# A change to a kernel

A Trainium2 kernel in raw Bass. Each change is traced through the code before it is run; then its result is given, and at the end why.

## The inputs

From the reference program:

~~~python
kernel_name = 'mk_conv_attn_hybrid_d2_conv_nhwc768_r4_8cf580'
~~~

The reference program's inputs, by name, type and shape:

~~~text
x: float32 [4, 16, 16, 192]
L0_conv_in_proj_w: float32 [192, 192]
L0_conv_conv_w: float32 [96, 1, 3, 3]
L0_conv_conv_b: float32 [96]
L0_conv_x_proj_w: float32 [4, 44, 96]
L0_conv_dt_projs_w: float32 [4, 96, 12]
L0_conv_dt_projs_b: float32 [4, 96]
L0_conv_A_logs: float32 [384, 16]
L0_conv_Ds: float32 [384]
L0_conv_out_norm_g: float32 [96]
L0_conv_out_norm_b: float32 [96]
L0_conv_out_proj_w: float32 [192, 96]
L1_attn_w_qkv: float32 [576, 192]
L1_attn_b_qkv: float32 [576]
L1_attn_w_proj: float32 [192, 192]
L1_attn_b_proj: float32 [192]
L1_attn_projection: float32 [64, 16]
L1_ffn_Wq: float32 [192, 192]
L1_ffn_bq: float32 [192]
L1_ffn_Wk: float32 [192, 192]
L1_ffn_bk: float32 [192]
L1_ffn_Wv: float32 [192, 192]
L1_ffn_bv: float32 [192]
L1_ffn_Wr: float32 [192, 12]
L1_ffn_br: float32 [12]
L1_ffn_Wo: float32 [192, 192]
L1_ffn_bo: float32 [192]
L1_ffn_ln_g: float32 [192]
L1_ffn_ln_b: float32 [192]
~~~

## The kernel

This version passes the check below. Parts that the changes do not touch are left out, as marked.

~~~python
from contextlib import ExitStack
import concourse.bass as bass
from concourse import mybir
F32 = mybir.dt.float32
BF16 = mybir.dt.bfloat16
ALU = mybir.AluOpType
ACT = mybir.ActivationFunctionType
AX_X = mybir.AxisListType.X
P = 128
IMAGES, SIDE, CH = 4, 16, 192
L = SIDE * SIDE
HALVES = 2
IMG = IMAGES // HALVES
TOK = IMG * L
TILES = TOK // P
CK = CH // 2
DI, NS, RANK, DIRS = 96, 16, 12, 4
GRP = P // NS
UNITS = DI // GRP
CHUNK = 32
CHUNKS = DI // CHUNK
PER_CHUNK = CHUNK // GRP
XROWS = RANK + 2 * NS
GN_SIZE = CH // 32
HEADS, HD, FEAT, TOPK = 12, 16, 64, 6
HPC = CK // HD
PAIRS = HEADS // 2
KERNEL_EPS = 0.001
PER_ROUND = TOPK // 2
RING = 3
SLOTS = 3
STATE_SLOTS = 4
Y_LAG = 3
SOFTPLUS_LINEAR = 40.0
SERIES_BELOW = 0.0025
LAG = 1
PRE_RAW, PRE_CLIP, PRE_EXP, PRE_SERIES, PRE_LN = -1, 0, 1, 2, 2
PRE_MAX, PRE_MAX_SERIES, PRE_INP = 3, 4, 4
PRE_HI, PRE_REST, PRE_MID, PRE_LO = (5, 5), (6, 7), (7, 8), (8, 8)
LOG_MAX = 82.0
CONST2 = 3 + 1 + HPC + TOPK
ONES = 9
BEHIND = (0, 0, 0, 6)
FIRST_STEP = 4
ADD_Y = 3
ACC_ROWS = IMG * (SIDE + 2) - 2
SCANS = HALVES * DIRS
SLOT_COUNT = SCANS * UNITS
FINAL_RING = 8
ATTN_STEPS = (["yT", "yn", "gT", "o", "tn", "tT", "q0", "q1", "q2", "kv00", "kv01", "kv10", "kv11", "cx", "at", "aT",
               "p", "un", "hT", "lg", "cr"])
HEAD_STEPS = ["s0", "t0", "s1", "w0", "t1", "w1"]
FFN_STEPS = ["wqk", "wv", "fq", "fk", "fv"] + HEAD_STEPS + ["fo", "rn"]
WEIGHT_STEPS = (["w_out", "w_pbd"] + [f"w_qk{i}{rc}{c}" for i in range(2) for rc in range(2) for c in range(2)]
                + ["w_v", "w_proj", "w_f0", "w_f1", "w_f2"])
PE_COST = {"q0": 2.4, "q1": 2.4, "q2": 2.4, "kv00": 2.3, "kv01": 2.3, "kv10": 2.3, "kv11": 2.3, "cx": 3, "at": 3.5, "wqk": 2,
           "wv": 2, "fq": 2.4, "fk": 1.6, "fv": 2, "o": 3, "p": 3, "lg": 4, "s0": 2.5, "s1": 2.5, "t0": 2.5, "t1": 2.5}
PE_COST_ELSE = 1.5
PE_ROOM = 4.0
FRONT_BESIDE = ((1, "xh"), (8, "conv0"), (16, "conv1"), (19, "silu"), (21, "z"))
WEIGHTS_FIRST = 14
UNITS_AFTER = {step: 1 for step in ("q0", "q1", "q2", "kv00", "kv01", "kv10", "wqk", "wv", "fq", "fk")}
UNITS_AFTER_ELSE = 2
NO_PRODUCT = {"yn", "tn", "un", "rn", "conv0", "conv1", "silu"}
def side_work():
    beside = [[] for _ in range(SLOT_COUNT)]
    for at, step in FRONT_BESIDE:
        beside[at].append((step, 1))
    for i, step in enumerate(WEIGHT_STEPS):
        beside[WEIGHTS_FIRST + 2 * i].append((step, 0))
    steps = ATTN_STEPS + FFN_STEPS
    done, ready = [0, 0], [DIRS * UNITS + FIRST_STEP, DIRS * UNITS + FIRST_STEP + 1]
    for u in range(DIRS * UNITS, SLOT_COUNT):
        held = 0.0
        for n in (0, 1):
            if ready[n] > u or done[n] >= (len(steps) if n == 0 else done[0]):
                continue
            step = steps[done[n]]
            if step in HEAD_STEPS and n % IMG:
                continue
            if held and held + PE_COST.get(step, PE_COST_ELSE) > PE_ROOM:
                continue
            held += PE_COST.get(step, PE_COST_ELSE)
            beside[u].append((step, n))
            done[n] += 1
            ready[n] = u + UNITS_AFTER.get(step, UNITS_AFTER_ELSE)
    at = {step: i for i, step in enumerate(steps)}
    done += [0, 0]
    rest = []
    while min(done) < len(steps):
        for n in range(IMAGES):
            if done[n] == len(steps) or (n and done[n - 1] < min(len(steps), done[n] + 1 + BEHIND[n])):
                continue
            if n >= IMG and (done[n] == at["tT"] and done[n - IMG] <= at["fv"] or done[n] == at["un"] and done[n - IMG] <= at["fo"]):
                continue
            rest.append((steps[done[n]], n))
            done[n] += 1
    return beside, rest
def products(step, n):
    if step in NO_PRODUCT:
        return []
    if step in WEIGHT_STEPS:
        return [step]
    if step in HEAD_STEPS:
        heads = range(int(step[1]), TOPK, 2)
        return {"s": [f"s{n}{j}" for j in heads], "t": [f"pt{n}{j}" for j in heads], "w": [f"pv{n}"] * (step == "w0")}[step[0]]
    return [f"{step}_{n}"]
def preparing(u, at):
    n = (u - at) // UNITS + 1
    if u == 0 and at < 0:
        return 1
    return n if (u - at) % UNITS == 0 and 1 <= n < SCANS and (at >= 0 or n > 1) else None
def ring_plan():
    beside, rest = side_work()
    names = ["w_in", "gm0", "w_xp", "w_dt", "gv0", "w_alog", "xh0_0", "xh1_0", "w_fold", "gm1", "z_0", "gv1", "d0"]
    for u in range(SLOT_COUNT):
        if preparing(u, PRE_RAW):
            names.append(f"d{preparing(u, PRE_RAW)}")
        for item in beside[u]:
            names += products(*item)
    early = len(names)
    for item in rest:
        names += products(*item)
    plan, held = {}, [0] * FINAL_RING
    for i, name in enumerate(names):
        at = i % RING if i < early else (i - early) % FINAL_RING
        plan[name] = (i, at, held[at])
        held[at] += 1
    return plan
def hybrid_kernel(nc, x, in_proj_w, conv_w, conv_b, x_proj_w, dt_w, dt_b, A_logs, Ds, norm_g, norm_b, out_proj_w,
                  w_qkv, b_qkv, w_proj, b_proj, projection, Wq, bq, Wk, bk, Wv, bv, Wr, br, Wo, bo, ln_g, ln_b, out):
    ring = ring_plan()
    x_d = x.rearrange("b h w c -> (b h w) c").rearrange("(t p) c -> p t c", p=P)
    out_d = out.rearrange("b h w c -> (b h w) c").rearrange("(t p) c -> p t c", p=P)
    with ExitStack() as ctx:
        ctx.enter_context(nc.allow_non_contiguous_dma(reason="small parameter vectors"))
        def sb(name, shape, dt=F32):
            return ctx.enter_context(nc.sbuf_tensor(name, shape, dt))
        def shared(name, *tenants):
            def words(shape, dt):
                n = 1
                for d in shape[1:]:
                    n *= d
                return n * (2 if dt == BF16 else 4) // 4
            room = sb(name, [P, max(sum(words(*t) for t in tenant) for tenant in tenants)])
            views = []
            for tenant in tenants:
                at = 0
                for shape, dt in tenant:
                    ap = room[0:shape[0], at:at + words(shape, dt)]
                    at += words(shape, dt)
                    if dt == BF16:
                        ap = ap.bitcast(BF16)
                    dims = "abcde"[:len(shape) - 1]
                    if len(dims) > 1:
                        ap = ap.rearrange(f"p ({' '.join(dims)}) -> p {' '.join(dims)}",
                                          **{d: shape[1 + i] for i, d in enumerate(dims)})
                    views.append(ap)
            return views
        def sem(name):
            return ctx.enter_context(nc.semaphore(name))
        step_bc = [ctx.enter_context(nc.psum_tensor(f"step_bc{i}", [P, TOK], F32)) for i in range(2)]
        inp_bc = [ctx.enter_context(nc.psum_tensor(f"inp_bc{i}", [P, TOK], F32)) for i in range(2)]
        y_acc = ctx.enter_context(nc.psum_tensor("y_acc", [P, TOK], F32))
        banks = [ctx.enter_context(nc.psum_tensor(f"ring{i}", [P, TOK], F32)) for i in range(RING)]
        banks += step_bc + inp_bc + [y_acc]
        def bank(name):
            return banks[ring[name][1]]
        x_tok = sb("x_tok", [P, HALVES * TILES, CH])
        cw = sb("cw", [DI, 9])
        cb = sb("cb", [DI, 2])
        dtb = sb("dtb", [DI, DIRS])
        dsk = sb("dsk", [DI, DIRS])
        gb = sb("gb", [P, 3, CH])
        proj = sb("proj", [FEAT, HD])
        wr = sb("wr", [CK + 1, 2, HEADS])
        wo = sb("wo", [CK, 2, CH])
        ident = sb("ident", [P, P])
        avg6 = sb("avg6", [CK, CK])
        band = sb("band", [P, 2 * DI - GRP])
        spread = sb("spread", [DI, PER_CHUNK, P], BF16)
        dmatch = sb("dmatch", [CK, HD])
        tri = sb("tri", [1, HEADS, HEADS])
        slot_no = sb("slot_no", [CK, TOPK])
        neg_half = sb("neg_half", [P, 8])
        a_log = sb("a_log", [P, DIRS * UNITS])
        a_neg = sb("a_neg", [P, DIRS * UNITS])
        outT = sb("outT", [DI, CH])
        dsum = sb("dsum", [DI, 1])
        qw = sb("qw", [CK + 1, 2, HEADS * FEAT])
        kvw = sb("kvw", [CK + 1, 2, 2, HPC * FEAT + CK])
        pjT = sb("pjT", [CK + 1, 2, CH])
        fT = sb("fT", [CK, 3, 2, CH + 1])
        qkvw, pjw, fw, kp = shared("room_a", [([CK, 6, CH + 1], F32), ([CK, 2, CH + 1], F32), ([CK, 3, 2, CH], F32)],
                                   [([P, TILES, HEADS * FEAT], F32)])
        xnT, irep, prep, pmask, qp = shared(
            "room_b", [([CK, 2, HALVES * TOK], F32), ([FEAT, HPC, FEAT], F32), ([FEAT, HPC, HD], F32), ([CK, HPC, FEAT], F32)],
            [([P, PAIRS, TOK], F32)])
        valr = sb("valr", [1, IMG, 3 * HEADS, HD])
        acc, opw, hn = shared("room_e", [([DI, ACC_ROWS, SIDE], F32), ([CK, 2, DI], F32)], [([P, TILES, CH], F32)])
        inT, dtT, yn, gt, eq = shared("room_f", [([CK, 2, CH], F32), ([RANK, DIRS, DI], F32)],
                                      [([P, TILES, DI], F32), ([1, HEADS, HEADS], F32), ([1, HEADS, HEADS], F32)])
        inw, xpw, dtw, alog, ze, tn = shared("room_h", [([DI, 2, CH], F32), ([XROWS, DIRS, DI], F32), ([DI, DIRS, RANK], F32),
                                                        ([DIRS * UNITS, P], F32)], [([P, TILES, DI], F32)],
                                             [([P, TILES, CH], F32)])
        sg, gT = shared("room_i", [([DI, TOK], F32)], [([DI, TOK], F32)])
        stack, prob1, probT1 = shared("room_s", [([DI, 2, CHUNKS, 2 * TOK], BF16)],
                                      [([P, PER_ROUND, 2, L], F32), ([P, PER_ROUND, 2, L], F32)])
        prob = [sb("prob0", [P, PER_ROUND, 2, L]), prob1]
        probT = [sb("probT0", [P, PER_ROUND, 2, L]), probT1]
        fq = [sb("fq0", [CK, 2, L])]
        fk = [sb(f"fk{i}", [CK, L]) for i in range(IMG)]
        fv = [sb(f"fv{i}", [P, 2, TOPK, 2 * HD]) for i in range(IMG)]
        wsv = [sb(f"wsv{i}", [CK + 1, 2, CK]) for i in range(IMG)]
        wos = [sb(f"wos{i}", [CK + 1, CH]) for i in range(IMG)]
        xpad, wsel1 = shared("room_w", [([DI, IMG, SIDE + 2, SIDE + 2], F32)], [([CK + 1, 2, 3, CK], F32)])
        wsel = [sb("wsel0", [CK + 1, 2, 3, CK]), wsel1]
        pbd, cT0 = shared("room_j", [([CK, HPC * FEAT], F32)], [([CK + 1, L], F32)])
        cT = [cT0, sb("cT1", [CK + 1, L])]
        b_rep = sb("b_rep", [P, 2, TOK])
        c_rep = sb("c_rep", [P, 2, TOK])
        pre_w = sb("pre_w", [DI, DIRS, DI + 2 * NS])
        bc = sb("bc", [P, TOK])
        spl = sb("spl", [DI, TOK])
        spe = sb("spe", [DI, TOK])
        sps = sb("sps", [DI, TOK])
        step2 = sb("step2", [DI, 2, TOK])
        hi = sb("hi", [DI, 2, TOK], BF16)
        mid = sb("mid", [DI, 2, TOK], BF16)
        lo = sb("lo", [DI, 2, TOK], BF16)
        sel_m = sb("sel_m", [CK, IMG, 2, TOPK, HD])
        sel_u = sb("sel_u", [CK, IMG, 2, TOPK, HD])
        (xs_room,) = shared("room_g", [([P, HALVES, DIRS, TOK], F32)])
        xs = xs_room[0:DI]
        later = xs_room[:, 0, 1:DIRS, :].rearrange("p k t -> p (k t)")
        fq.append(xs_room[0:CK, 0, 0, :].rearrange("p (c l) -> p c l", c=2))
        n = TILES * CH
        ao = later[:, 0:n].rearrange("p (t c) -> p t c", t=TILES)
        res = later[:, n:2 * n].rearrange("p (t c) -> p t c", t=TILES)
        conv_out = [acc[:, b * (SIDE + 2):b * (SIDE + 2) + SIDE, :].rearrange("p y x -> p (y x)") for b in range(IMG)]
        gst = sb("gst", [CK, 2 * IMAGES, 6])
        gmv = sb("gmv", [CK, 2 * IMAGES, 2])
        gdv = sb("gdv", [CK, 2 * IMAGES])
        gmean = sb("gmean", [CK, 2 * IMAGES])
        gva = sb("gva", [CK, 2 * IMAGES])
        gve = sb("gve", [CK, 2 * IMAGES])
        gsq = sb("gsq", [CK, 2 * IMAGES])
        grs = sb("grs", [CK, 2 * IMAGES])
        gbi = sb("gbi", [CK, 2 * IMAGES])
        z = sb("z", [P, HALVES, TILES, DI])
        decay = sb("decay", [P, SLOTS, IMG, L])
        state = sb("state", [P, STATE_SLOTS, TOK])
        outp = sb("outp", [P, SLOTS, TOK])
        y_sum = sb("y_sum", [DI, TOK])
        mst = sb("mst", [P, 4, TILES, 6])
        mv = sb("mv", [P, 4, TILES, 2])
        rs = sb("rs", [P, 4, TILES])
        tT = sb("tT", [CK + 1, 2, TOK])
        aT = hT = tT
        v1 = sb("v1", [P, TILES, HEADS, HD + 1])
        cbd = sb("cbd", [P, IMG, PAIRS, 2 * (HD + 1)])
        arec = sb("arec", [P, TILES, HEADS])
        rin = sb("rin", [CK + 1, 2, IMG])
        lg = sb("lg", [1, IMG, HEADS])
        rank = sb("rank", [1, IMG, HEADS])
        val = sb("val", [1, IMG, 3, HEADS])
        msum = sb("msum", [1, IMG, HEADS])
        col = sb("col", [CK, 3, 2, IMG])
        hot = sb("hot", [CK, 2, 2, IMG, TOPK])
        nmax = [sb(f"nmax{i}", [P, PER_ROUND, 2]) for i in range(2)]
        nmaxs = [sb(f"nmaxs{i}", [P, PER_ROUND, 2]) for i in range(2)]
        psum_row = [sb(f"psum_row{i}", [P, PER_ROUND, 2]) for i in range(2)]
        prec = [sb(f"prec{i}", [P, PER_ROUND, 2]) for i in range(2)]
        gn_banks = [step_bc[0], step_bc[1], inp_bc[0], inp_bc[1]]
        S = {n: sem("s_" + n) for n in (
            "w_in w_op w_xp w_alog w_small w_gb w_qkv w_proj w_ffn w_wo w_bo zeroed const const2 ones ident filled repl small neg_a "
            "gn_turned gn_stats gn_dev gn_var gn_eps gn_rsqrt gn_bias xn padded z_kept gate_e gate_s conv conv_e xs0 xs "
            "a_exp raw b_there c_there sp_t sp_s sp_l sp_max sp_in sp_exp sp_ln step hi rest mid lo bc_step bc_inp decay drive state outp y_mm y_ev y_part "
            "stat_y agg_y eps_y rsqrt_y norm_y gate stat_t agg_t eps_t rsqrt_t norm_t ctx_lo a_rec att "
            "stat_u agg_u eps_u rsqrt_u norm_u router_in logit_eq rank slot_of vals val_rows hot sel "
            "stat_r agg_r eps_r rsqrt_r norm_r wsel_zero fin"
        ).split()}
        S["outd"] = [sem(f"s_outd{b}") for b in range(IMG)]
        S["stack"] = [sem(f"s_stack{j}") for j in range(CHUNKS)]
        S["x"] = [sem(f"s_x{h}") for h in range(HALVES)]
        for n in ("key", "prob_max", "prob_bias", "prob", "prob_rec", "prob_divided", "weighed"):
            S[n] = [sem(f"s_{n}{i}") for i in range(2)]
        free = [sem(f"s_free{i}") for i in range(FINAL_RING)]
        beside, rest = side_work()
        def fetched(eng, name):
            eng.wait_ge(S["filled"], ring[name][0] + 1)
        def reuse(eng, name):
            _, at, held = ring[name]
            if held:
                eng.wait_ge(free[at], held)
        def taken(eng, name):
            eng.wait_ge(freed(name), ring[name][2] + 1)
        def freed(name):
            return free[ring[name][1]]
        def round_of(n, j):
            return n // IMG * 2 + j % 2, j // 2, n // IMG * TOPK + j % 2 * PER_ROUND + j // 2
        def round_before(n, j):
            return (n, j - 1) if j % 2 else (n - IMG, j + 1) if n >= IMG else None
        def key_count(n, step):
            return 4 * (n // IMG) + 2 * int(step[2]) + int(step[3]) + 1
        block = ctx.enter_context(nc.Block())
        @block.sync
        def _(sp):
            for h in range(HALVES):
                sp.dma_start(x_tok[:, h * TILES:(h + 1) * TILES, :], x_d[:, h * TILES:(h + 1) * TILES, :]).then_inc(S["x"][h], 16)
            sp.dma_start(inw[:], in_proj_w.rearrange("(o p) c -> p o c", p=DI)).then_inc(S["w_in"], 16)
            sp.dma_start(xpw[:], x_proj_w.rearrange("k r c -> r k c")).then_inc(S["w_xp"], 16)
# ... lines 313 to 336 left out
            def repeat(n, at, dst, gone, there):
                if n >= 2:
                    sp.wait_ge(S[gone], UNITS * (n - 1))
                for c in range(GRP):
                    sp.dma_start(dst[c * NS:(c + 1) * NS, n % 2, :], bc[at:at + NS, :]).then_inc(S[there], 16)
            for n in range(SCANS):
                taken(sp, f"d{n}")
                repeat(n, DI, b_rep, "drive", "b_there")
                if n > 0:
                    repeat(n, DI + NS, c_rep, "outp", "c_there")
                if n >= 2:
                    sp.wait_ge(S["bc_inp"], UNITS * (n - 1))
                for j in range(CHUNKS):
                    for part, (src, s) in enumerate(((hi, "hi"), (mid, "mid"), (lo, "lo"))):
                        sp.wait_ge(S[s], 2 * (n + 1))
                        sp.dma_start(stack[CHUNK * part:CHUNK * (part + 1), n % 2, j, :],
                                     src[CHUNK * j:CHUNK * (j + 1), :, :]).then_inc(S["stack"][j], 16)
                    if n == 0 and j == 0:
                        repeat(n, DI + NS, c_rep, "outp", "c_there")
            for n in range(IMAGES):
# ... lines 357 to 362 left out
        def _(pool):
# ... lines 364 to 392 left out
            def inv_sqrt(dst, src, ready, count, done):
                pool.wait_ge(S[ready], count)
                g.tensor_tensor(dst, src, neg_half[0:dst.shape[0], 0:dst.shape[1]], ALU.pow).then_inc(S[done], 1)
# ... lines 396 to 412 left out
            def orders(h):
                pool.wait_ge(S["xs0"], IMG * (h + 1))
                grid = xs[:, h, 0, :].rearrange("p (b y x) -> p b x y", b=IMG, x=SIDE)
                rows = xs[:, h, 0, :].rearrange("p (b l) -> p b l", b=IMG)
                for b in range(IMG):
                    g.tensor_copy(xs[:, h, 1, b * L:(b + 1) * L].rearrange("p (x y) -> p x y", x=SIDE),
                                  grid[:, b, :, :]).then_inc(S["xs"], 1)
                g.tensor_copy(xs[:, h, 2, :].rearrange("p (b l) -> p b l", b=IMG), rows[:, :, ::-1]).then_inc(S["xs"], 1)
                for b in range(IMG):
                    g.tensor_copy(xs[:, h, 3, b * L:(b + 1) * L].rearrange("p (x y) -> p x y", x=SIDE),
                                  grid[:, b, ::-1, ::-1]).then_inc(S["xs"], 1)
            def series(n):
                pool.wait_ge(S["sp_exp"], n + 1)
                pool.wait_ge(S["sp_max"], n)
                g.tensor_scalar(sps[:], spe[:], -0.5, 1.0, ALU.mult, ALU.add).then_inc(S["sp_t"], 1)
                pool.wait_ge(S["sp_t"], n + 1)
                g.tensor_tensor(sps[:], sps[:], spe[:], ALU.mult).then_inc(S["sp_s"], 1)
            def left_of_mid(n, i):
                pool.wait_ge(S["mid"], 2 * n + i + 1)
                g.tensor_tensor(lo[:, i, :], step2[:, i, :], mid[:, i, :], ALU.subtract).then_inc(S["lo"], 1)
            def weigh(u):
                n, g12 = u // UNITS, u % UNITS
                if g12 == 0:
                    pool.wait_ge(S["c_there"], 16 * GRP * (n + 1))
                pool.wait_ge(S["state"], u + 1)
                if u >= SLOTS:
                    pool.wait_ge(S["y_mm"], u - SLOTS + 1)
                g.tensor_tensor(outp[:, u % SLOTS, :], state[:, u % STATE_SLOTS, :], c_rep[:, n % 2, :],
                                ALU.mult).then_inc(S["outp"], 1)
# ... lines 442 to 456 left out
            for u in range(SLOT_COUNT):
                if u > 0:
                    weigh(u - 1)
                if preparing(u, PRE_SERIES):
                    series(preparing(u, PRE_SERIES))
                for i in range(2):
                    if preparing(u, PRE_LO[i]):
                        left_of_mid(preparing(u, PRE_LO[i]), i)
                for item in beside[u - LAG] if u >= LAG else []:
                    side(*item)
            weigh(SLOT_COUNT - 1)
# ... lines 468 to 472 left out
        def _(act):
            a = nc.scalar
            def evac(name, *copies):
                fetched(act, name)
                for dst, src in copies:
                    ins = a.copy(dst, src)
                ins.then_inc(freed(name), 1)
# ... lines 480 to 484 left out
            def group_normed(h, b):
                for c in range(2):
                    s = 4 * h + 2 * c + b
                    a.activation(xnT[:, c, h * TOK + b * L:h * TOK + (b + 1) * L],
                                 gn_banks[2 * h + c][0:CK, b * L:(b + 1) * L],
                                 ACT.Identity, bias=gbi[:, s:s + 1], scale=grs[:, s:s + 1]).then_inc(S["xn"], 1)
# ... lines 491 to 537 left out
            def weights(step):
                if step == "w_out":
                    evac("w_out", (outT[:], bank("w_out")[0:DI, 0:CH]))
                elif step[:4] == "w_qk":
                    i, rc, c = (int(d) for d in step[4:])
                    rows, n = CK + c, HPC * FEAT
                    dst = qw[0:rows, c, rc * n:(rc + 1) * n] if i == 0 else kvw[0:rows, c, rc, 0:n]
                    evac(step, (dst, bank(step)[0:rows, 0:n]))
                elif step in ("w_v", "w_proj"):
                    srcs = bank(step)[:, 0:2 * CH].rearrange("p (c o k) -> p c o k", c=2, o=2)
                    dsts = [kvw[0:CK + c, c, :, HPC * FEAT:] if step == "w_v" else
                            pjT[0:CK + c, c, :].rearrange("p (o k) -> p o k", o=2) for c in range(2)]
                    evac(step, *[(dsts[c], srcs[0:CK + c, c, :, :]) for c in range(2)])
                elif step[:3] == "w_f":
                    evac(step, (fT[:, int(step[3]), :, 0:CH], bank(step)[0:CK, 0:2 * CH].rearrange("p (o k) -> p o k", o=2)))
            def pre_raw(n):
                fetched(act, f"d{n}")
                if n > 0:
                    act.wait_ge(S["lo"], 2 * n)
                a.activation(step2[:, 0, :], bank(f"d{n}")[0:DI, :], ACT.Identity,
                             bias=dtb[:, n % DIRS:n % DIRS + 1]).then_inc(S["raw"], 1)
                if n > 0:
                    act.wait_ge(S["b_there"], 16 * GRP * n)
                    act.wait_ge(S["c_there"], 16 * GRP * n)
                a.copy(bc[DI:, :], bank(f"d{n}")[DI:, :]).then_inc(freed(f"d{n}"), 1)
            def pre_softplus(n):
                act.wait_ge(S["sp_in"], n + 1)
                if n > 0:
                    act.wait_ge(S["sp_s"], n)
                a.activation(spe[:], spl[:], ACT.Exp).then_inc(S["sp_exp"], 1)
                act.wait_ge(S["sp_exp"], n + 1)
                a.activation(spl[:], spe[:], ACT.Ln, bias=1.0).then_inc(S["sp_ln"], 1)
            def pre_hi(n, i):
                act.wait_ge(S["step"] if i else S["sp_max"], n + 1)
                if n > 0:
                    for j in range(CHUNKS):
                        act.wait_ge(S["stack"][j], 16 * 3 * n)
                a.copy(hi[:, i, :], step2[:, i, :]).then_inc(S["hi"], 1)
            def pre_mid(n, i):
                act.wait_ge(S["rest"], 2 * n + i + 1)
                a.copy(mid[:, i, :], step2[:, i, :]).then_inc(S["mid"], 1)
            def expo(u):
                act.wait_ge(S["bc_step"], u + 1)
                if u >= SLOTS:
                    act.wait_ge(S["state"], u - SLOTS + 1)
                at = u % (DIRS * UNITS)
                a.activation(decay[:, u % SLOTS, :, 1:L],
                             step_bc[u % 2][:, :].rearrange("p (b l) -> p b l", b=IMG)[:, :, 1:L],
                             ACT.Exp, scale=a_neg[:, at:at + 1]).then_inc(S["decay"], 1)
            def turned_probs(n, j):
                p, i = n % IMG, j // 2
                if j % 2:
                    fetched(act, f"pv{n}")
                elif n >= IMG:
                    act.wait_ge(S["weighed"][p], n // IMG)
                name = f"pt{n}{j}"
                evac(name, (probT[p][:, i, :, :].rearrange("p a b -> p (a b)"), bank(name)[:, :]))
            def exp_scores(n, j):
                p = n % IMG
                _, i, count = round_of(n, j)
                name = f"s{n}{j}"
                act.wait_ge(S["prob_bias"][p], count + 1)
                before = round_before(n, j)
                if before:
                    fetched(act, "pt%d%d" % before)
                for q in range(2):
                    a.activation(prob[p][:, i, q, :], bank(name)[:, q * L:(q + 1) * L], ACT.Exp,
                                 bias=nmaxs[p][:, i, q:q + 1], scale=HD ** -0.5,
                                 accum_out=psum_row[p][:, i, q:q + 1]).then_inc(S["prob"][p] if q == 0 else freed(name), 1)
            def side(step, n):
                h, b = n // IMG, n % IMG
# ... lines 609 to 617 left out
                elif step in ("tT", "aT"):
                    if step == "tT" and n >= IMG:
                        fetched(act, f"fv_{n - IMG}")
                    evac(name, (tT[0:CK, :, img], bank(name)[0:CK, :].rearrange("p (c l) -> p c l", c=2)))
                elif step == "hT":
                    fetched(act, name)
                    for c in range(2):
                        a.activation(hT[0:CK, c, img], bank(name)[0:CK, c * L:(c + 1) * L], ACT.Copy,
                                     accum_out=rin[0:CK, c, b:b + 1]).then_inc(S["router_in"] if c == 0 else freed(name), 1)
                elif step[:2] == "kv":
                    t, j = 2 * b + int(step[2]), int(step[3])
# ... lines 629 to 652 left out
                elif step in ("fq", "fk"):
                    if step == "fq":
                        evac(name, (fq[p][:].rearrange("p e l -> p (e l)") if b == 0 else fq[p].rearrange("p e l -> p (e l)"),
                                    bank(name)[0:CK, :]))
                    else:
                        evac(name, (fk[p][:], bank(name)[0:CK, 0:L]))
                elif step == "fv":
# ... lines 660 to 678 left out
            for u in range(SLOT_COUNT):
                expo(u)
                if preparing(u, PRE_RAW + LAG):
                    pre_raw(preparing(u, PRE_RAW + LAG))
                if preparing(u, PRE_EXP):
                    pre_softplus(preparing(u, PRE_EXP))
                for i in range(2):
                    if preparing(u, PRE_HI[i]):
                        pre_hi(preparing(u, PRE_HI[i]), i)
                    if preparing(u, PRE_MID[i]):
                        pre_mid(preparing(u, PRE_MID[i]), i)
                for item in beside[u - LAG] if u >= LAG else []:
                    side(*item)
            for item in beside[SLOT_COUNT - LAG]:
# ... lines 693 to 696 left out
        def _(dve):
# ... lines 698 to 702 left out
            def group_stats(h):
                for c in range(2):
                    dve.wait_ge(S["gn_turned"], 2 * h + c + 1)
                    for b in range(IMG):
                        v.bn_stats(gst[:, 4 * h + 2 * c + b, :], gn_banks[2 * h + c][0:CK, b * L:(b + 1) * L]).then_inc(S["gn_stats"], 1)
                dve.wait_ge(S["gn_stats"], 8 * h + 4)
                for s in range(4 * h, 4 * h + 4):
                    v.bn_aggr(gmv[:, s, :], gst[:, s, :]).then_inc(S["gn_stats"], 1)
            def group_scales(h):
# ... lines 712 to 721 left out
                fetched(dve, f"gv{h}")
                v.tensor_scalar(gve[:, four], bank(f"gv{h}")[0:CK, 0:4], 1e-5, None, ALU.add).then_inc(freed(f"gv{h}"), 1)
                taken(dve, f"gv{h}")
                v.tensor_scalar(gmean[:, four], gmean[:, four], -1.0, None, ALU.mult).then_inc(S["gn_eps"], 1)
                dve.wait_ge(S["gn_rsqrt"], h + 1)
                v.tensor_tensor(gbi[:, four], gmean[:, four], grs[:, four], ALU.mult).then_inc(S["gn_bias"], 1)
# ... lines 728 to 730 left out
            fetched(dve, "w_alog")
            v.tensor_scalar(a_log[:], bank("w_alog")[:, 0:DIRS * UNITS], LOG_MAX, None, ALU.min).then_inc(freed("w_alog"), 1)
            v.memset(v1[:, :, :, HD:HD + 1], 1.0).then_inc(S["ones"], 1)
            v.memset(cbd[:], 0.0).then_inc(S["ones"], 1)
            v.memset(rin[CK:CK + 1, :, :], float(L)).then_inc(S["ones"], 1)
            dve.wait_ge(S["w_small"], 64)
            def front(step, h):
                if step in ("conv0", "conv1"):
                    for i in (range(5) if step == "conv0" else range(5, 9)):
                        window = xpad[:].rearrange("p b y x -> p (b y) x")[:, i // 3:i // 3 + ACC_ROWS, i % 3:i % 3 + SIDE]
                        sums = acc[:]
                        if i == 0:
                            taken(dve, f"xh_{h}")
                            dve.wait_ge(S["xs0"], IMG * h)
                            v.tensor_scalar(sums, window, cw[:, 0:1], cb[:, 0:1], ALU.mult, ALU.add).then_inc(S["conv"], 1)
                        else:
                            dve.wait_ge(S["conv"], 9 * (IMG + h - 1) + i)
                            v.scalar_tensor_tensor(sums, window, cw[:, i:i + 1], sums, ALU.mult, ALU.add).then_inc(S["conv"], 1)
# ... lines 749 to 759 left out
            def weights(step):
                if step == "w_out":
                    dve.wait_ge(S["w_qkv"], 48)
                    dve.wait_ge(S["ident"], 1)
                    v.tensor_copy(prep[:], proj[:].unsqueeze(1).to_broadcast([FEAT, HPC, HD])).then_inc(S["repl"], 1)
                    v.tensor_copy(irep[:], ident[0:FEAT, 0:FEAT].unsqueeze(1).to_broadcast([FEAT, HPC, FEAT])).then_inc(S["repl"], 1)
                if step == "w_pbd":
                    fetched(dve, "w_pbd")
                    dve.wait_ge(S["const"], 8)
                    v.scalar_tensor_tensor(pbd[:], bank("w_pbd")[0:CK, 0:HPC * FEAT], float(HD) ** -0.25,
                                           pmask[:].rearrange("p a b -> p (a b)"), ALU.mult, ALU.mult).then_inc(freed("w_pbd"), 1)
            for b in range(IMG):
                taken(dve, f"xh{b}_0")
                for i in range(9):
                    window = xpad[:, b, i // 3:i // 3 + SIDE, i % 3:i % 3 + SIDE]
                    sums = conv_out[b].rearrange("p (y x) -> p y x", y=SIDE)
                    if i == 0:
                        v.tensor_scalar(sums, window, cw[:, 0:1], cb[:, 0:1], ALU.mult, ALU.add).then_inc(S["conv"], 1)
                    else:
                        dve.wait_ge(S["conv"], 9 * b + i)
                        v.scalar_tensor_tensor(sums, window, cw[:, i:i + 1], sums, ALU.mult, ALU.add).then_inc(S["conv"], 1)
# ... lines 781 to 785 left out
            dve.wait_ge(S["a_exp"], 1)
            v.tensor_scalar(a_neg[:], a_neg[:], -1.0, None, ALU.mult).then_inc(S["neg_a"], 1)
            v.memset(wsel[0][:], 0.0).then_inc(S["wsel_zero"], 1)
            for i in range(IMG):
                v.memset(cT[i][CK:CK + 1, :], 1.0).then_inc(S["ones"], 1)
            v.reduce_sum(dsum[:], dsk[:], AX_X).then_inc(S["small"], 1)
            def pre_clip(n):
                dve.wait_ge(S["raw"], n + 1)
                v.tensor_scalar(spl[:], step2[:, 0, :], SOFTPLUS_LINEAR, None, ALU.min).then_inc(S["sp_in"], 1)
            def pre_ln(n):
                dve.wait_ge(S["sp_ln"], n + 1)
                v.scalar_tensor_tensor(spl[:], spe[:], SERIES_BELOW, spl[:], ALU.is_ge, ALU.mult).then_inc(S["sp_l"], 1)
            def pre_max(n):
                dve.wait_ge(S["sp_l"], 2 * n + 1)
                v.tensor_tensor(step2[:, 0, :], step2[:, 0, :], spl[:], ALU.max).then_inc(S["sp_l"], 1)
            def pre_max_series(n):
                dve.wait_ge(S["sp_l"], 2 * n + 2)
                dve.wait_ge(S["sp_s"], n + 1)
                v.tensor_tensor(step2[:, 0, :], step2[:, 0, :], sps[:], ALU.max).then_inc(S["sp_max"], 1)
            def pre_inp(n):
                h, k = n // DIRS, n % DIRS
                dve.wait_ge(S["sp_max"], n + 1)
                if k > 0:
                    dve.wait_ge(S["xs"], 5 * (h + 1))
                v.tensor_tensor(step2[:, 1, :], step2[:, 0, :], xs[:, h, k, :], ALU.mult).then_inc(S["step"], 1)
            def left_of_hi(n, i):
                dve.wait_ge(S["hi"], 2 * n + i + 1)
                v.tensor_tensor(step2[:, i, :], step2[:, i, :], hi[:, i, :], ALU.subtract).then_inc(S["rest"], 1)
            def drive_of(u):
                n = u // UNITS
                if u % UNITS == 0:
                    dve.wait_ge(S["b_there"], 16 * GRP * (n + 1))
                dve.wait_ge(S["bc_inp"], u + 1)
                v.tensor_tensor(inp_bc[u % 2][:, :], b_rep[:, n % 2, :], inp_bc[u % 2][:, :],
                                ALU.mult).then_inc(S["drive"], 1)
            def scan(u):
                dve.wait_ge(S["drive"], u + 1)
                dve.wait_ge(S["decay"], u + 1)
                if u >= STATE_SLOTS:
                    dve.wait_ge(S["outp"], u - STATE_SLOTS + 1)
                v.tensor_tensor_scan(state[:, u % STATE_SLOTS, :], decay[:, u % SLOTS, :, :].rearrange("p b l -> p (b l)"),
                                     inp_bc[u % 2][:, :], 0.0, ALU.mult, ALU.add).then_inc(S["state"], 1)
            def add_y(n):
                h, k = n // DIRS, n % DIRS
                dve.wait_ge(S["y_mm"], UNITS * (n + 1))
                rows = y_sum[:].rearrange("p (b l) -> p b l", b=IMG)
                turned = y_sum[:].rearrange("p (b y x) -> p b x y", b=IMG, x=SIDE)
# ... lines 833 to 840 left out
                elif k == 2:
                    v.tensor_tensor(rows, rows, y_acc[0:DI, :].rearrange("p (b l) -> p b l", b=IMG)[:, :, ::-1],
                                    ALU.add).then_inc(S["y_ev"], 1)
                else:
                    for b in range(IMG):
                        src = y_acc[0:DI, b * L:(b + 1) * L].rearrange("p (x y) -> p x y", x=SIDE)
                        if k == 3:
                            src = src[:, ::-1, ::-1]
                        v.tensor_tensor(turned[:, b, :, :], turned[:, b, :, :], src, ALU.add).then_inc(S["y_ev" if b else "y_part"], 1)
            def statistics(n, i, src_of, tag, eps):
                b = n % IMG
                for t in range(2):
                    v.bn_stats(mst[:, i, 2 * b + t, :], src_of(t)).then_inc(S["stat_" + tag], 1)
                dve.wait_ge(S["stat_" + tag], 2 * (n + 1))
                for t in range(2):
                    v.bn_aggr(mv[:, i, 2 * b + t, :], mst[:, i, 2 * b + t, :]).then_inc(S["agg_" + tag], 1)
                dve.wait_ge(S["agg_" + tag], 2 * (n + 1))
                v.tensor_scalar(mv[:, i, 2 * b:2 * b + 2, 1], mv[:, i, 2 * b:2 * b + 2, 1], eps, None, ALU.add).then_inc(S["eps_" + tag], 1)
            def normed(n, i, dst, src_of, tag):
                b = n % IMG
                dve.wait_ge(S["rsqrt_" + tag], n + 1)
                for t in range(2):
                    v.tensor_scalar(dst[:, 2 * b + t, :], src_of(t), mv[:, i, 2 * b + t, 0:1], rs[:, i, 2 * b + t:2 * b + t + 1],
                                    ALU.subtract, ALU.mult).then_inc(S["norm_" + tag], 1)
            def normed_affine(n, i, dst, src_of, tag, gain, bias, product=None):
                b = n % IMG
                dve.wait_ge(S["rsqrt_" + tag], n + 1)
                dve.wait_ge(S["w_gb"], 64)
                each = 3 if product else 4
                for t in range(2):
                    v.scalar_tensor_tensor(dst[:, 2 * b + t, :], src_of(t), mv[:, i, 2 * b + t, 0:1], gain, ALU.subtract,
                                           ALU.mult).then_inc(freed(product) if product and t == 1 else S["norm_" + tag], 1)
                dve.wait_ge(S["norm_" + tag], each * n + each - 2)
                if product:
# ... lines 875 to 878 left out
            def residual(dst, src, name):
                fetched(dve, name)
                v.tensor_tensor(dst, src, bank(name)[:, 0:2 * CH].rearrange("p (t c) -> p t c", t=2), ALU.add).then_inc(freed(name), 1)
                taken(dve, name)
            def route(n):
# ... lines 884 to 886 left out
                lg_, val_, rank_, msum_ = lg[:, b, :], val[:, b, :, :], rank[:, b, :], msum[:, b, :]
                v.tensor_scalar(lg_, bank(name)[0:1, 0:HEADS], 1.0 / L, None, ALU.mult).then_inc(freed(name), 1)
                taken(dve, name)
                li = lg_.unsqueeze(2).to_broadcast([1, HEADS, HEADS])
# ... lines 891 to 899 left out
                dve.wait_ge(S["rank"], 5 * n + 4)
                v.tensor_scalar(val_[:, 2, :], rank_, float(TOPK), None, ALU.is_lt).then_inc(S["rank"], 1)
                dve.wait_ge(S["rank"], 5 * n + 5)
                v.tensor_tensor(gt[:], tri[:], val_[:, 2, :].unsqueeze(1).to_broadcast([1, HEADS, HEADS]), ALU.mult).then_inc(S["slot_of"], 1)
# ... lines 904 to 909 left out
            def row_max(n, j):
                p = n % IMG
                _, i, count = round_of(n, j)
                name = f"s{n}{j}"
                fetched(dve, name)
                v.tensor_reduce(nmax[p][:, i, :], bank(name)[:, :].rearrange("p (q k) -> p q k", q=2), AX_X, ALU.max).then_inc(S["prob_max"][p], 1)
                dve.wait_ge(S["prob_max"][p], count + 1)
                before = round_before(n, j)
                if before:
                    taken(dve, "s%d%d" % before)
                v.tensor_scalar(nmaxs[p][:, i, :], nmax[p][:, i, :], -(HD ** -0.5), None, ALU.mult).then_inc(S["prob_bias"][p], 1)
            def divide_by_sum(n, j):
                p = n % IMG
                _, i, count = round_of(n, j)
                taken(dve, f"s{n}{j}")
                v.reciprocal(prec[p][:, i, :], psum_row[p][:, i, :]).then_inc(S["prob_rec"][p], 1)
                dve.wait_ge(S["prob_rec"][p], count + 1)
                for q in range(2):
                    v.tensor_scalar(prob[p][:, i, q, :], prob[p][:, i, q, :], prec[p][:, i, q:q + 1], None,
                                    ALU.mult).then_inc(S["prob_divided"][p], 1)
            def keep_heads(n):
                dve.wait_ge(S["weighed"][n % IMG], n // IMG + 1)
                v.tensor_copy(cT[n % IMG][0:CK, :], bank(f"pv{n}")[0:CK, 0:L]).then_inc(freed(f"pv{n}"), 1)
            def side(step, n):
# ... lines 934 to 953 left out
                elif step[0] == "q":
                    fetched(dve, name)
                    i = 2 * int(step[1])
                    v.tensor_scalar(qp[:, i:i + 2, b * L:(b + 1) * L], bank(name)[:, :].rearrange("p (i l) -> p i l", i=2),
                                    KERNEL_EPS, KERNEL_EPS, ALU.add, ALU.max).then_inc(freed(name), 1)
                elif step[:2] == "kv":
                    t, j, w = 2 * b + int(step[2]), int(step[3]), HPC * FEAT
                    fetched(dve, name)
                    v.tensor_scalar(kp[:, t, j * w:(j + 1) * w], bank(name)[:, 0:w], KERNEL_EPS, KERNEL_EPS,
                                    ALU.add, ALU.max).then_inc(S["key"][b], 1)
                elif step == "at":
                    fetched(dve, name)
# ... lines 966 to 968 left out
                    for t in range(2):
                        v.tensor_tensor(ao[:, 2 * b + t, :].rearrange("p (h d) -> p h d", d=HD), src[:, t, :, 0:HD],
                                        arec[:, 2 * b + t, :].unsqueeze(2).to_broadcast([P, HEADS, HD]),
                                        ALU.mult).then_inc(S["att"] if t == 0 else freed(name), 1)
                elif step == "p":
                    residual(tk, tk, name)
# ... lines 975 to 1029 left out
            for u in range(SLOT_COUNT):
                if u % UNITS == ADD_Y and u > UNITS:
                    add_y(u // UNITS - 1)
                drive_of(u)
                scan(u)
                for at, part in ((PRE_CLIP, pre_clip), (PRE_LN, pre_ln), (PRE_MAX, pre_max), (PRE_MAX_SERIES, pre_max_series), (PRE_INP, pre_inp)):
                    if preparing(u, at):
                        part(preparing(u, at))
                for i in range(2):
                    if preparing(u, PRE_REST[i]):
                        left_of_hi(preparing(u, PRE_REST[i]), i)
                for item in beside[u - LAG] if u >= LAG else []:
                    side(*item)
            add_y(SCANS - 1)
            for item in beside[SLOT_COUNT - LAG]:
                side(*item)
# ... lines 1046 to 1048 left out
        def _(pe):
            t_ = nc.tensor
            idn = ident[:]
            def begin(name):
                reuse(pe, name)
                return bank(name)
            def done(ins):
                ins.then_inc(S["filled"], 1)
            pe.wait_ge(S["ident"], 1)
            def turn_input(h):
                pe.wait_ge(S["x"][h], 16)
                for c in range(2):
                    for t in range(TILES):
                        ins = t_.transpose(gn_banks[2 * h + c][0:CK, t * P:(t + 1) * P],
                                           x_tok[:, h * TILES + t, c * CK:(c + 1) * CK], idn)
                    ins.then_inc(S["gn_turned"], 1)
            def group_means(h):
                b_ = begin(f"gm{h}")
                pe.wait_ge(S["const"], 8)
                pe.wait_ge(S["gn_stats"], 8 * h + 8)
                done(t_.matmul(b_[0:CK, 0:4], avg6[:], gmv[:, 4 * h:4 * h + 4, 0], start=True, stop=True))
            def group_vars(h):
                b_ = begin(f"gv{h}")
                pe.wait_ge(S["gn_var"], h + 1)
                done(t_.matmul(b_[0:CK, 0:4], avg6[:], gva[:, 4 * h:4 * h + 4], start=True, stop=True))
# ... lines 1074 to 1092 left out
            pe.wait_ge(S["w_alog"], 16)
            done(t_.transpose(b_[:, 0:DIRS * UNITS], alog[:], ident[0:DIRS * UNITS, 0:DIRS * UNITS]))
            turn_input(1)
            taken(pe, "w_in")
# ... lines 1097 to 1108 left out
            def front(step, h):
                b_ = begin(f"{step}_{h}")
                pe.wait_ge(S["xn"], 4 * (h + 1))
                if step == "xh":
                    for c in range(2):
                        ins = t_.matmul(b_[0:DI, :], inT[:, c, 0:DI], xnT[:, c, h * TOK:(h + 1) * TOK], start=(c == 0), stop=(c == 1))
                else:
                    for t in range(TILES):
                        for c in range(2):
# ... lines 1118 to 1121 left out
            def weights(name):
# ... lines 1123 to 1136 left out
                elif name in ("w_v", "w_proj"):
                    w, base = (qkvw, 4) if name == "w_v" else (pjw, 0)
                    if name == "w_proj":
                        pe.wait_ge(S["w_proj"], 32)
                    for c in range(2):
                        for o in range(2):
                            ins = t_.transpose(b_[0:CK + c, (2 * c + o) * CK:(2 * c + o + 1) * CK],
                                               w[:, base + o, c * CK:(c + 1) * CK + c], ident[0:CK, 0:CK])
                else:
                    pe.wait_ge(S["w_ffn"], 96)
                    for oc in range(2):
# ... lines 1148 to 1151 left out
            def pre(n):
                h, k = n // DIRS, n % DIRS
                if k == 0:
                    pe.wait_ge(S["xs0"], IMG * (h + 1))
                else:
                    pe.wait_ge(S["xs"], 5 * (h + 1))
                b_ = begin(f"d{n}")
                done(t_.matmul(b_[:, :], pre_w[:, k, :], xs[:, h, k, :], start=True, stop=True))
            def spread_out(u):
                n, g12 = u // UNITS, u % UNITS
                j, q = g12 // PER_CHUNK, g12 % PER_CHUNK
                if q == 0:
# ... lines 1164 to 1172 left out
            def sum_states(u):
                n, g12 = u // UNITS, u % UNITS
                pe.wait_ge(S["outp"], u + 1)
                if g12 == 0 and n > 0:
                    pe.wait_ge(S["y_ev"], n)
                at = DI - GRP - GRP * g12
                t_.matmul(y_acc[0:DI, :], band[:, at:at + DI], outp[:, u % SLOTS, :],
                          start=(g12 == 0), stop=(g12 == UNITS - 1)).then_inc(S["y_mm"], 1)
            def scores(n, r):
                p = n % IMG
                heads = range(r, TOPK, 2)
                banks_ = [begin(f"s{n}{j}") for j in heads]
                for q in range(2):
                    for j, b_ in zip(heads, banks_):
                        rows = slice(2 * HD * (j // 2), 2 * HD * (j // 2 + 1))
                        ins = t_.matmul(b_[:, q * L:(q + 1) * L], fq[p][rows, r, q * P:(q + 1) * P], fk[p][rows, :],
                                        start=True, stop=True)
                        if q == 1:
                            done(ins)
            def turn_probs(n, r):
                p = n % IMG
                for j in range(r, TOPK, 2):
                    b_ = begin(f"pt{n}{j}")
                    pe.wait_ge(S["prob_divided"][p], 2 * (round_of(n, j)[2] + 1))
                    for kt in range(2):
                        for q in range(2):
                            ins = t_.transpose(b_[:, (2 * kt + q) * P:(2 * kt + q + 1) * P],
                                               prob[p][:, j // 2, q, kt * P:(kt + 1) * P], idn)
                    done(ins)
            def weigh_values(n, r):
                p = n % IMG
                b_ = begin(f"pv{n}") if r == 0 else bank(f"pv{n}")
                for j in range(r, TOPK, 2):
                    taken(pe, f"pt{n}{j}")
                for kt in range(2):
                    for j in range(r, TOPK, 2):
                        ins = t_.matmul(b_[2 * HD * (j // 2):2 * HD * (j // 2 + 1), 0:L], fv[p][:, kt, j, :],
                                        probT[p][:, j // 2, kt, :], start=(r == 0 and kt == 0), stop=(r == 1 and kt == 1))
                if r == 0:
                    done(ins)
                else:
                    ins.then_inc(S["weighed"][p], 1)
            def turn(b_, src, b):
                for c in range(2):
                    for t in range(2):
                        ins = t_.transpose(b_[0:CK, c * L + t * P:c * L + (t + 1) * P], src[:, 2 * b + t, c * CK:(c + 1) * CK], idn)
                done(ins)
            def side(step, n):
                h, b = n // IMG, n % IMG
                p = b
                if step in NO_PRODUCT:
                    return
                if step in WEIGHT_STEPS:
                    weights(step)
                    return
                if step in ("xh", "z"):
                    front(step, n)
                    return
                if step in HEAD_STEPS:
                    {"s": scores, "t": turn_probs, "w": weigh_values}[step[0]](n, int(step[1]))
                    return
                b_ = begin(f"{step}_{n}")
                at0 = b * L
# ... lines 1236 to 1330 left out
                elif step in ("fq", "fk"):
                    taken(pe, f"wqk_{n}")
                    for u, which in enumerate((0, 1) if step == "fq" else (2,)):
                        for c in range(2):
                            ins = t_.matmul(b_[0:CK, u * L:(u + 1) * L], wsel[p][0:CK + c, c, which, :],
# ... lines 1336 to 1365 left out
            for u in range(SLOT_COUNT):
                if u + 1 < SLOT_COUNT:
                    spread_out(u + 1)
                if u >= Y_LAG:
                    sum_states(u - Y_LAG)
                if preparing(u, PRE_RAW):
                    pre(preparing(u, PRE_RAW))
                for item in beside[u]:
                    side(*item)
            for u in range(SLOT_COUNT - Y_LAG, SLOT_COUNT):
                sum_states(u)
            pe.wait_ge(S["y_ev"], SCANS)
            for item in rest:
                side(*item)
_INS = ["x"] + ["L0_conv_" + n for n in ("in_proj_w", "conv_w", "conv_b", "x_proj_w", "dt_projs_w", "dt_projs_b", "A_logs",
# ... lines 1381 to 1383 left out
_OUTS = [((4, 16, 16, 192), "float32")]
def kernel(**inputs):
# ... lines 1386 to 1391 left out
    for name in _INS:
        a = _np.ascontiguousarray(inputs[name])
        arrays[f"in_{name}_dram"] = a
        args.append(nc.dram_tensor(f"in_{name}_dram", a.shape, _mybir.dt.from_np(a.dtype), kind="ExternalInput").ap())
    for i, (shape, dtype) in enumerate(_OUTS):
        dt = _mybir.dt.from_np(_np.dtype(dtype))
        args.append(nc.dram_tensor(f"out_{i}_dram", shape, dt, kind="ExternalOutput").ap())
    hybrid_kernel(nc, *args)
    r = _run(nc, [arrays], core_ids=[0])
    got = tuple(r.results[0][f"out_{i}_dram"] for i in range(len(_OUTS)))
    return got[0]
~~~

## The check

Each version is built for the chip and then run in the instruction-level simulator with its race detector on. The run must end, and the outputs must be finite and agree with the reference within bounds. A version can fail by a data race, a semaphore race, a deadlock, NaN or inf, wrong values, a read of memory that it has not written, or a refusal by the build. The simulator fills memory that was never written with NaN and refuses most reads of bytes that still belong to an earlier tile.

## Change 1, to the kernel above

~~~diff
--- before.py
+++ after.py
@@ -34,9 +34,10 @@
 SOFTPLUS_LINEAR = 40.0
 SERIES_BELOW = 0.0025
 LAG = 1
-PRE_RAW, PRE_CLIP, PRE_EXP, PRE_SERIES, PRE_LN = -1, 0, 1, 2, 2
-PRE_MAX, PRE_MAX_SERIES, PRE_INP = 3, 4, 4
-PRE_HI, PRE_REST, PRE_MID, PRE_LO = (5, 5), (6, 7), (7, 8), (8, 8)
+PRE_RAW, PRE_CLIP, PRE_EXP, PRE_SERIES, PRE_LN = -4, -3, -2, -1, -1
+PRE_MAX, PRE_MAX_SERIES, PRE_INP = 0, 1, 2
+PRE_HI, PRE_REST, PRE_MID, PRE_LO = (2, 3), (4, 5), (5, 6), (6, 6)
+SECOND_LATER = 3
 LOG_MAX = 82.0
 CONST2 = 3 + 1 + HPC + TOPK
 ONES = 9
@@ -107,9 +108,9 @@
     return [f"{step}_{n}"]
 def preparing(u, at):
     n = (u - at) // UNITS + 1
-    if u == 0 and at < 0:
+    if u == max(0, at + SECOND_LATER):
         return 1
-    return n if (u - at) % UNITS == 0 and 1 <= n < SCANS and (at >= 0 or n > 1) else None
+    return n if (u - at) % UNITS == 0 and 1 < n < SCANS else None
 def ring_plan():
     beside, rest = side_work()
     names = ["w_in", "gm0", "w_xp", "w_dt", "gv0", "w_alog", "xh0_0", "xh1_0", "w_fold", "gm1", "z_0", "gv1", "d0"]
~~~

### Trace

1. Hunks.
- Constants: every preparation offset moves. PRE_RAW goes -1 to -4, clip 0 to -3, exp 1 to -2, series and ln 2 to -1, max 3 to 0, max_series 4 to 1, inp 4 to 2, hi (5,5) to (2,3), rest (6,7) to (4,5), mid (7,8) to (5,6), lo (8,8) to (6,6). This touches step2, spl, spe, sps, hi, mid, lo, bc, their semaphores and the ring banks named d{n}. `SECOND_LATER = 3` is new.
- preparing: n = 1 now fires at `u == max(0, at + SECOND_LATER)`; n >= 2 fires at u = at + 12(n-1), since UNITS = 96/8 = 12. ring_plan and the Pool, ACT, DVE and PE loops call it.

2. Does each preparation still fire once per stage? For n = 1, raw on PE max(0,-1) = 0; raw on ACT (at -3) 0; clip 0; exp 1; series 2; ln 2; max 3; max_series 4; inp 5; hi 5 and 6; rest 7 and 8; mid 8 and 9; lo 9 and 9. For n = 2, PE raw 8, ACT raw 9, clip 9, exp 10, series and ln 11, max 12, max_series 13, inp 14, hi 14 and 15, rest 16 and 17, mid 17 and 18, lo 18 and 18. For n = 7, PE raw is 68 and lo is 78, below SLOT_COUNT = 96. No stage is lost or doubled.

3. Does the ring order differ from PE's order? ring_plan appends `d{preparing(u, PRE_RAW)}` before beside[u], and PE calls pre(...) before the side items of the same u. Both use the same function: d1 at 0, d2 at 8, d3 at 20. They agree.

4. Can n = 1 get through its early stages? pre_raw(1) at ACT u=0 waits lo >= 2, then b_there and c_there >= 16*8 = 128. SP issues both n = 0 repeats inside its n = 0 trip, with no wait on scans there, so these can arrive. Clip waits raw >= 2. Exp at u=1 waits sp_in >= 2. Pool series at u=2 waits sp_exp >= 2 and sp_max >= 1. DVE ln at u=2 waits sp_ln >= 2, and max at u=3 follows. max_series at u=4 waits sp_s >= 2. hi(1,0) at ACT u=5 waits sp_max >= 2 and each stack[j] >= 48, all from SP's n = 0 trip. hi(1,1) at u=6 waits step >= 2, given by DVE u=5. All of these producers stand earlier.

5. Is the shared step2 still guarded for n = 2? `act.wait_ge(S["lo"], 2 * n)` in pre_raw holds the rewrite of step2[:, 0, :] until lo = 4, so there is no overwrite race. The question becomes whether lo = 4 is reachable by then.

6. ACT's trip at u=9, in code order:
- expo(9).
- `preparing(u, PRE_RAW + LAG)`: at = -3, (9+3)//12+1 = 2 with remainder 0, and 9 is not max(0,0). So pre_raw(2) runs and waits lo >= 4.
- pre_softplus: at = -2, (11)%12 is not 0 and 9 is not 1, so nothing runs.
- hi: none. mid i=1: at = 6, max(0,9) = 9, so pre_mid(1, 1) runs after pre_raw(2).

7. Who brings lo to 4? Each preparation adds two, as SP's `2 * (n + 1)` wait expects. n = 0 gives 2; left_of_mid(1,0) at Pool u=9 waits mid >= 3, which ACT's pre_mid(1,0) at u=8 supplies, so lo becomes 3. left_of_mid(1,1) waits mid >= 2*1+1+1 = 4. The fourth mid increment comes only from pre_mid(1,1), which stands behind pre_raw(2) on ACT. Thus ACT waits for lo = 4, Pool waits for mid = 4, and mid = 4 sits behind ACT's wait.

8. Might the ACT queue pass the wait? The Trainium skill describes ScalarE's queue as strict FIFO, and here the wait stands in ACT's own program ahead of the copy. No printed line lets pre_mid(1,1) go first. In the old code lo(1) was Pool u=8, mid(1,1) ACT u=8, and pre_raw(2) ACT u=12, so the order was sound. For n >= 3 the new spacing is sound too: mid(2,1) is u=18 and pre_raw(3) is u=21. Only the n = 1 shift by 3 meets n = 2.

9. Effect on the others: SP's n = 1 trip waits lo >= 4, so its stack copies never complete. ACT issues no expo(10), so scan(10) waits on decay >= 11. Everything stops.

10. Remaining places: drive, scan, weigh and sum_states keep their waits. Bodies of side, front and group_scales are partly left out; they cannot supply the ordering of two printed calls in ACT's loop.

11. Forecast: early stages of n = 1 are ordered by waits, and no race shows before u=9. The cycle ACT pre_raw(2), Pool left_of_mid(1,1), ACT pre_mid(1,1) is certain on every schedule, so a deadlock is expected.

Verdict before the run: it deadlocks (chance of passing: 2 in 100).

### Result

The version deadlocked.

~~~text
DeadlockException: Deadlock detected!
simulate(): machine quiescent with 8 timeline(s) still parked — deadlock:
  Core 0: ACT waits for PL, PL waits for ACT.
  Core 0: ACT is stuck at I-997 (Activation, kernel.py:558): s_lo (Sem151) is 3 and must be >= 4. PL I-500 (TensorTensor, kernel.py:433) would add 1, but PL is stuck at it; 12 more instructions would add to it.
  Core 0: PL is stuck at I-500 (TensorTensor, kernel.py:433): s_mid (Sem150) is 3 and must be >= 4. ACT I-1002 (TensorCopy, kernel.py:579) would add 1, but comes 3 instructions after I-997, where ACT is stuck; 12 more instructions would add to it.
  Core 0: SP is stuck at I-138 (DMACopy, kernel.py:353): s_mid (Sem150) is 3 and must be >= 4. ACT I-1002 (TensorCopy, kernel.py:579) would add 1, but comes 3 instructions after I-997, where ACT is stuck; 12 more instructions would add to it.
  Core 0: DVE is stuck at I-2006 (TensorScalarPtr, kernel.py:795): s_raw (Sem137) is 2 and must be >= 3. ACT I-997 (Activation, kernel.py:558) would add 1, but ACT is stuck at it; 5 more instructions would add to it.
  Core 0: PE is stuck at I-3542 (EventSemaphore, just before kernel.py:1168): s_stack0 (Sem197) is 64 and must be >= 96. SP I-138 (DMACopy, kernel.py:353) would add 16, but SP is stuck at it; 19 more instructions would add to it.
~~~

## Trying a fix

Step 7 found this fault. ACT I-997 is `pre_raw(2)`, needing s_lo 4; PL I-500 is the second `left_of_mid` for n = 1, needing s_mid 4; ACT I-1002 is `pre_mid(1, 1)`, three instructions behind I-997. `SECOND_LATER = 3` puts it there.

~~~diff
--- before.py
+++ after.py
@@ -38,5 +38,5 @@
 PRE_MAX, PRE_MAX_SERIES, PRE_INP = 0, 1, 2
 PRE_HI, PRE_REST, PRE_MID, PRE_LO = (2, 3), (4, 5), (5, 6), (6, 6)
-SECOND_LATER = 3
+SECOND_LATER = 2
 LOG_MAX = 82.0
 CONST2 = 3 + 1 + HPC + TOPK
~~~

With 2, `pre_mid(1, 1)` and both `left_of_mid` calls for n = 1 fall at u = 8, before `pre_raw(2)` at ACT u = 9. The new point is exp at u = 0: it waits for a clip that DVE issues after `scan(0)`, fed by the earlier `expo(0)`. PE still places d1 at 0 and d2 at 8, so the ring is unchanged. A later fault in left-out side work remains possible, but the printed waits look sound. Chance of passing: 86 in 100.

The patched version passed the check.

The run confirms that with `SECOND_LATER = 2` the cycle is gone and the check passes; the patched version was not run on a chip. The patch cures the fault by placement and leaves every wait in place. For n = 1 it gives up one trip of delay from exp onward, while raw and clip stay at u = 0. Scans from n = 2 keep the change's offsets, so the earlier preparation survives.

## Why change 1 failed

The rule is in the code: a wait may not stand ahead, on its own engine, of an increment that it needs, directly or through other engines. ACT's loop calls `pre_raw` before `pre_mid`, so the last `mid` stage of one scan has to fall on an earlier trip than the raw stage of the next. Before the change the distance protected these lines: `pre_mid(1, 1)` stood at u = 8 and `pre_raw(2)` at u = 12. A chip would hang too, as the waits are real semaphores in program order.

The trace in hindsight. The forecast was right, and steps 6 and 7 decided it.

Step 9 is false in two places. "waits lo >= 4, so its stack copies never complete": SP stops earlier, at mid >= 4 for j = 0, and one scan 1 copy had completed (s_stack0 = 48 + 16 = 64). "scan(10) waits on decay >= 11": DVE never gets there, since `pre_clip(2)` at u = 9 waits raw >= 3 and raw is 2.

No second fault showed. Step 10 set aside left-out bodies; the result confirms that they did not matter to this cycle. The patched version shows the earlier stages sound in the simulator.

To carry over. When stage offsets of a software pipeline move, tabulate the loop trip of each stage for neighbouring items, the specially placed first one included, and check, across trips and in the code order within a shared trip, that no call waits for an increment that a later call on the same engine must make or enable.
